# A change to a kernel

A Trainium2 kernel in raw Bass. Each change is traced through the code before it is run; then its result is given, and at the end why.

## The inputs

From the reference program:

~~~python
kernel_name = 'mk_lm_tower_d2_tok_ids768_r4_0ce7c9'
~~~

The reference program's inputs, by name, type and shape:

~~~text
x: int32 [4, 1024]
L0_tok_weight: float32 [192, 50257]
L0_attn_W_qkv: float32 [12, 16, 48]
L0_attn_b_qkv: float32 [12, 48]
L0_attn_W_out: float32 [192, 192]
L0_attn_b_out: float32 [192]
L0_ffn_router_w: float32 [192, 8]
L0_ffn_router_b: float32 [8]
L0_ffn_w1: float32 [8, 192, 512]
L0_ffn_w2: float32 [8, 192, 512]
L0_ffn_w3: float32 [8, 512, 192]
L1_attn_w_qkv: float32 [576, 192]
L1_attn_b_qkv: float32 [576]
L1_attn_w_proj: float32 [192, 192]
L1_attn_b_proj: float32 [192]
L1_attn_projection: float32 [64, 16]
L1_ffn_w_router: float32 [8, 192]
L1_ffn_expert_bias: float32 [8]
L1_ffn_Wg: float32 [8, 384, 192]
L1_ffn_Wu: float32 [8, 384, 192]
L1_ffn_Wd: float32 [8, 192, 384]
L1_ffn_sg: float32 [384, 192]
L1_ffn_su: float32 [384, 192]
L1_ffn_sd: float32 [192, 384]
~~~

## The kernel

This version passes the check below. Parts that the changes do not touch are left out, as marked.

~~~python
from contextlib import ExitStack, contextmanager
import numpy as np
import concourse.bass as bass
from concourse import mybir
F32 = mybir.dt.float32
BF16 = mybir.dt.bfloat16
I32 = mybir.dt.int32
U32 = mybir.dt.uint32
ALU = mybir.AluOpType
ACT = mybir.ActivationFunctionType
AX = mybir.AxisListType
P = 128
D = 192
DB = D - P
B, S = 4, 1024
T = B * S
NT = T // P
CT = 4
CHUNK = CT * P
TB = S // P
H, HD = 12, 16
GH = 4
NG = H // GH
GD = GH * HD
# ... lines 25 to 27 left out
PARTS = 3
Q_STACK = (0, 0, 1, 1, 0, 2)
K_STACK = (0, 1, 0, 1, 2, 0)
MAIN = DB // HD
LEAST = -3.0e38
MAX_ROW = (len(Q_STACK) - MAIN) * HD
# ... lines 34 to 36 left out
START = 1
CHUNKS = NT // CT
# ... lines 39 to 41 left out
class Semaphores:
# ... lines 43 to 55 left out
    def make_ready(self, eng):
        for sem in self.waiting:
            eng.sem_inc(sem, START)
# ... lines 59 to 61 left out
def numbered(names, n):
    return [f"{name}{i}" for name in names.split() for i in range(n)]
class Chain:
    def __init__(self, eng, sem, per_turn=0, turn=0):
        self.eng, self.sem, self.base, self.n, self.per_turn = eng, sem, turn * per_turn, 0, per_turn
    def __call__(self, ins):
        self.n += 1
        ins.then_inc(self.sem, 1)
        self.eng.wait_ge(self.sem, START + self.base + self.n)
def sems(new_sem, names):
    return {n: new_sem(n) for n in names.split()}
def layer_norm_stats(nc, dve, link, tiles, stats, mv, var_eps, var_ready):
    dve.nop(nofuse=True)
    for j, tile in enumerate(tiles):
# ... lines 76 to 82 left out
def layer_norm_apply(nc, link, tiles, normed, mv, var_eps, std, tmp):
    link(nc.vector.reciprocal(tmp, std))
    link(nc.vector.tensor_tensor(tmp, tmp, var_eps, ALU.mult))
    link(nc.vector.tensor_tensor(tmp, tmp, std, ALU.add))
    link(nc.vector.tensor_scalar(tmp, tmp, 0.5, None, ALU.mult))
    link(nc.vector.reciprocal(tmp, tmp))
    for j, tile in enumerate(tiles):
        last = nc.vector.tensor_scalar(normed[:, j, :], tile, mv[:, j, 0:1], tmp[:, j:j + 1],
                                       ALU.subtract, ALU.mult)
# ... lines 92 to 102 left out
def main_rows_of(odd):
    return slice(odd * DB, (odd + 1) * DB)
def rest_rows_of(odd):
    return slice(odd * DB, odd * DB + MAX_ROW + 1)
def load_stack(eng, s, b, g, which, odd):
    main, rest, order = ((s.q_main, s.q_rest, Q_STACK), (s.k_main, s.k_rest, K_STACK))[which]
    for k, part in enumerate(order):
        stack, row = (main, odd * DB + k * HD) if k < MAIN else (rest, odd * DB + (k - MAIN) * HD)
        src = s.qk_parts[which, part, bass.ds(b * D + g * GD, GD), :].rearrange("(s u r) t -> u r s t", u=2, r=HD)
        eng.dma_start(stack[row:row + HD, g, :, :], src[odd]).then_inc(s.loaded[g], 16)
STACK_LOADS = 4 * len(Q_STACK)
def load_stacks(eng, s, b, g):
# ... lines 115 to 120 stand in the diff
        def sb(name, shape, dt=F32):
            return ctx.enter_context(nc.sbuf_tensor("ep_" + name, shape, dt))
        h, v_nat, ps = s.h, s.v_nat, s.psum
        ids = sb("ids", [P, NT], I32)
        w_a = sb("w_a", [P, 2, P])
        w_b = sb("w_b", [DB, P])
        wv_a = sb("wv_a", [P, D])
        wv_b = sb("wv_b", [DB + 1, D])
        bias = sb("bias", [P, 3])
        first_root = sb("first_root", [P, 1])
        stats = sb("stats", [P, 2, CT, 6])
        mv = sb("mv", [P, 2, CT, 2])
        var_eps = sb("var_eps", [P, 2, CT])
        std = sb("std", [P, 2, CT])
        tmp = sb("tmp", [P, 2, CT])
        xn = sb("xn", [P, 2, CT, D])
        xt_a = sb("xt_a", [P, 2, CHUNK])
        xt_b = sb("xt_b", [DB + 1, 2, CHUNK])
        rest = sb("rest", [P, 2, 3, CHUNK])
# ... lines 140 to 147 stand in the diff
        @block.gpsimd
        def _(pool):
            nc.gpsimd.memset(s.ident[:], 0.0).then_inc(m["ep_pool_link"], 1)
            pool.wait_ge(m["ep_pool_link"], START + 1)
            nc.gpsimd.affine_select(out=s.ident[:], in_=s.ident[:], compare_op=ALU.not_equal, fill=1.0, base=0,
                                    pattern=[[-1, P]], channel_multiplier=1).then_inc(m["ep_ident"], 1)
            pool.wait_ge(m["ep_ids"], START + 16)
            GATHERED_AHEAD = 3
            for chunk in range(-GATHERED_AHEAD, NT // CT):
                for t in range((chunk + GATHERED_AHEAD) * CT, min((chunk + GATHERED_AHEAD + 1) * CT, NT)):
                    if t >= TB:
                        pool.wait_ge(gathered[t % TB], 16 * (t // TB))
# ... lines 160 to 170 stand in the diff
            for dst, src in ((w_a[:], a["w0_qk_a"]), (w_b[:], a["w0_qk_b"]), (wv_a[:], a["w0_v"][0:P, :]),
                             (wv_b[:], a["w0_v"][P:D + 1, :]), (bias[:], a["b0_qk"])):
# ... lines 173 to 187 stand in the diff
                            sp.wait_ge(two["sent"][w], START + 64)
                    if 0 <= early < 4:
                        load_stack(sp, s, 0, 0, early // 2, early % 2)
        @block.vector
        def _(dve):
            nc.vector.memset(xt_b[DB:DB + 1, :, :], 1.0).then_inc(m["ep_ones"], 1)
            def norm(c):
                k, u = divmod(c, 2)
# ... lines 196 to 199 left out
                layer_norm_stats(nc, dve, link, tiles, stats[:, u], mv[:, u], var_eps[:, u], two["var"][u])
                return link, tiles
            def normalise(c, link, tiles):
                k, u = divmod(c, 2)
                dve.wait_ge(two["std"][u], START + k + 1)
                dve.wait_ge(two["xt_ps"][u], START + k)
                layer_norm_apply(nc, link, tiles, xn[:, u], mv[:, u], var_eps[:, u], std[:, u],
                                 tmp[:, u]).then_inc(two["xn"][u], 1)
# ... lines 208 to 226 stand in the diff
            nc.scalar.activation(first_root[:], s.ident[:, 0:1], ACT.Sqrt)
            act.wait_ge(m["ep_weights"], START + 80)
            act.wait_ge(m["ep_ones"], START + 1)
            def root(c):
                k, u = divmod(c, 2)
                act.wait_ge(two["var"][u], START + k + 1)
                nc.scalar.activation(std[:, u], var_eps[:, u], ACT.Sqrt).then_inc(two["std"][u], 1)
            def copy_xt(c):
                k, u = divmod(c, 2)
                act.wait_ge(two["xt_ps"][u], START + k + 1)
                act.wait_ge(two["v_ps"][u], START + 2 * k)
                nc.scalar.copy(xt_a[:, u, :], ps[:, PS_XA, :]).then_inc(two["xt"][u], 1)
                nc.scalar.copy(xt_b[0:DB, u, :], ps[0:DB, PS_XB, :]).then_inc(two["xt"][u], 1)
            def high(c, r):
                k, u = divmod(c, 2)
                act.wait_ge(m["ep_qk_ps"], START + 3 * c + r + 1)
                act.wait_ge(two["sent"][u], START + 64 * k)
                nc.scalar.activation(parts[:, u, r, 0, :], ps[:, PS_QK + r, :], ACT.Identity,
                                     bias=bias[:, r:r + 1]).then_inc(two["high"][u], 1)
            def middle(c, r):
                act.wait_ge(m["ep_rest"], START + 3 * c + r + 1)
                nc.scalar.copy(parts[:, c % 2, r, 1, :], rest[:, c % 2, r, :]).then_inc(two["middle"][c % 2], 1)
            def copy_v(c, half):
                k, u = divmod(c, 2)
                act.wait_ge(two["v_ps"][u], START + 2 * k + half + 1)
# ... lines 252 to 258 left out
            for c in range(CHUNKS):
                for r in range(3):
                    high(c, r)
                    if r == 0 and c + 2 < CHUNKS:
                        root(c + 2)
                middle(c, 0)
                if c + 1 < CHUNKS:
                    copy_xt(c + 1)
                middle(c, 1)
                copy_v(c, 0)
                middle(c, 2)
                copy_v(c, 1)
        @block.tensor
        def _(pe):
# ... lines 273 to 275 left out
            def transpose(c):
                k, u = divmod(c, 2)
                pe.wait_ge(two["xn"][u], START + k + 1)
                if c:
                    k0, u0 = divmod(c - 1, 2)
                    pe.wait_ge(two["xt"][u0], START + 2 * (k0 + 1))
                for j in range(CT):
                    nc.tensor.transpose(ps[:, PS_XA, j * P:(j + 1) * P], xn[:, u, j, 0:P], s.ident[:])
                    last = nc.tensor.transpose(ps[0:DB, PS_XB, j * P:(j + 1) * P], xn[:, u, j, P:D], s.ident[:])
                last.then_inc(two["xt_ps"][u], 1)
            transpose(0)
            for c in range(CHUNKS):
                k, u = divmod(c, 2)
                pe.wait_ge(two["xt"][u], START + 2 * (k + 1))
# ... lines 290 to 299 left out
                for half in range(2):
                    pe.wait_ge(m["ep_v_left"], START + 2 * c)
                    for j in range(2):
                        toks = slice((2 * half + j) * P, (2 * half + j + 1) * P)
# ... lines 304 to 306 left out
                    last.then_inc(two["v_ps"][u], 1)
def softmax_attention(nc, a, s):
    with ExitStack() as ctx:
# ... lines 310 to 320 left out
        v_ext = sb("v_ext", [P, NG, TB, GH, W])
        probs = sb("probs", [P, 2, GH, HALF])
        out_t = sb("out_t", [P, 2, HALF])
        half_max = sb("half_max", [P, NG, GH, TB, 2])
        row_max = sb("row_max", [P, NG, GH, TB])
        max_rows = sb("max_rows", [GH * TB, NG, P], BF16)
# ... lines 327 to 331 left out
        max_dram = nc.dram_tensor("max_rows_dram", [NG, GH * TB, P], BF16, kind="Internal").ap()
        def per_group(name):
            return [new_sem(f"sa_{name}{g}") for g in range(NG)]
# ... lines 335 to 345 left out
        GROUPS = B * NG
# ... lines 347 to 355 left out
        before = pairs_of(0, 0, PAIRS) + pairs_of(1, 0, 2) + ["rows"] + pairs_of(1, 2, AHEAD)
# ... lines 357 to 376 left out
        place = {u: i for i, u in enumerate(order)}
# ... lines 378 to 380 left out
            r, k = turn(place[unit])
            return ring_free[r], START + k + 1
        def load_max(sp, g, b):
            sp.dma_start(max_dram[g], max_rows[:, g, :]).then_inc(max_stored[g], 16)
            sp.wait_ge(max_stored[g], START + 16 * (b + 1))
            rows = max_dram[g].rearrange("(o s u k) t -> u o s (k t)", o=1, u=2, k=TB)
            for odd in range(2):
                row = odd * DB + MAX_ROW
# ... lines 389 to 396 stand in the diff
            sp.wait_ge(rows_taken, START + 1)
            load_max(sp, 0, 0)
            for n in range(GROUPS - 1):
                b, g = divmod(n, NG)
                sp.wait_ge(*taken(("rows", n + 1)))
                load_max(sp, (n + 1) % NG, (n + 1) // NG)
                if b + 1 < B:
                    sp.wait_ge(scores_done[g], START + 2 * STEPS * (b + 1))
                    for u in range(2):
                        sp.wait_ge(s.parts_sent[u], START + 4 * 16 * (b + 2))
                    load_stacks(sp, s, b + 1, g)
        @block.gpsimd
        def _(pool):
# ... lines 410 to 414 left out
            for odd in range(2):
                row = odd * DB + MAX_ROW
                nc.gpsimd.memset(k_rest[row:row + 1, :, :, :], 1.0).then_inc(ones_row, 1)
# ... lines 418 to 433 left out
            def extend_v(n):
                b, g = divmod(n, NG)
                pool.wait_ge(pv_done[g], START + STEPS * b)
                src = v_nat[:, b * TB:(b + 1) * TB, g * GD:(g + 1) * GD]
                nc.gpsimd.tensor_copy(v_ext[:, g, :, :, 0:HD], src.rearrange("p t (s d) -> p t s d", s=GH)
                                      ).then_inc(v_ready[g], 1)
            def divide(n, half):
                b, g = divmod(n, NG)
# ... lines 442 to 447 left out
            for n in range(NG):
                extend_v(n)
            router_constants()
            for n in range(GROUPS):
                for half in range(2):
                    divide(n, half)
                if n + NG < GROUPS:
                    extend_v(n + NG)
            pool.wait_ge(out_done, START + 2 * GROUPS)
        @block.vector
        def _(dve):
            def maximum(unit, r, k):
                n, hd, qt, half = unit[1:]
                dve.wait_ge(ring_full[r], START + k + 1)
                nc.vector.tensor_reduce(half_max[:, n % NG, hd, qt, half:half + 1], ps[:, 4 + r, :], AX.X,
                                        ALU.max).then_inc(ring_free[r], 1)
            def combine(n, written):
                for sem, count in written:
                    dve.wait_ge(sem, count)
                g = n % NG
# ... lines 468 to 487 left out
            newest = {n: max(i for i, u in enumerate(order) if u[:2] == ("max", n)) for n in range(1, GROUPS)}
            combine_at = {min(newest[n] + SLOTS, place[("rows", n)]): n for n in newest}
            invert_at = {place[u] + 2 * PER: u[1:] for u in order if u[0] == "out"}
            for i, unit in enumerate(order):
# ... lines 492 to 503 left out
        def _(act):
            def exps(n, st):
                b, g = divmod(n, NG)
                for pair in range(2):
                    act.wait_ge(scores_done[g], START + 2 * STEPS * b + 2 * st + pair + 1)
                    if pair == 0 and (n > 0 or st >= 2):
                        pn, pst = (n, st - 2) if st >= 2 else (n - 1, STEPS + st - 2)
                        act.wait_ge(pv_done[pn % NG], START + STEPS * (pn // NG) + pst + 1)
                    nc.scalar.activation(probs[:, st % 2, 2 * pair:2 * pair + 2, :], ps[:, 2 * pair:2 * pair + 2, :],
                                         ACT.Exp, scale=SCALE0).then_inc(exp_done[g], 1)
            def copy_out(n, half):
                act.wait_ge(pv_done[n % NG], START + STEPS * (n // NG) + TB * (half + 1))
# ... lines 516 to 521 left out
            def take_rows(n, r, k):
                act.wait_ge(ring_full[r], START + k + 1)
                if n >= NG:
                    act.wait_ge(max_stored[n % NG], START + 16 * (n // NG))
                nc.scalar.activation(max_rows[:, n % NG, :], ps[0:GH * TB, 4 + r, 0:P], ACT.Identity, scale=-1.0
# ... lines 527 to 552 left out
            for i, (n, st) in enumerate(steps):
# ... lines 554 to 563 left out
        def _(pe):
            def scores(n, st, pair):
                b, g = divmod(n, NG)
# ... lines 567 to 570 left out
                if (n, st) != (0, 0):
                    pn, pst = (n, st - 1) if st else (n - 1, STEPS - 1)
                    pe.wait_ge(exp_done[pn % NG], START + 2 * STEPS * (pn // NG) + 2 * pst + pair + 1)
                keys, queries = slice(kt * P, (kt + 1) * P), slice(half * HALF, (half + 1) * HALF)
# ... lines 575 to 583 left out
            def produce(unit, r, k):
                kind, n = unit[0], unit[1]
                b, g = divmod(n, NG)
# ... lines 587 to 607 left out
            def times_v(n, st):
                b, g = divmod(n, NG)
# ... lines 610 to 619 left out
            def differences_of(i, n, p, qt):
# ... lines 621 to 629 left out
                bank, queries = 4 * (i % 2), slice(qt * P, (qt + 1) * P)
# ... lines 631 to 657 left out
            for i, (n, st) in enumerate(steps):
# ... lines 659 to 667 left out
def close_attention(nc, a, s):
    with ExitStack() as ctx:
# ... lines 670 to 675 left out
        rows_ta = sb("rows_ta", [P, 2, CHUNK])
        rows_tb = sb("rows_tb", [DB + 1, 2, CHUNK])
        x2_t = sb("x2_t", [P, 2, 2, CHUNK])
# ... lines 679 to 681 left out
        std = sb("std", [P, 2, CT])
        tmp = sb("tmp", [P, 2, CT])
        weights = s.out_weights
# ... lines 685 to 687 left out
        rows_act, var, std_done, x2_act, x2_dve, added = (new_sem("ca_" + n) for n in (
            "rows_act", "var", "std", "x2_act", "x2_dve", "added"))
        block = ctx.enter_context(nc.Block(no_gpsimd_drain=True))
        PS_A, PS_B, PS_O, PS_XA, PS_XB, PS_L = 0, 1, 2, 4, 5, 6
        def tiles_of(c, first=0, n=CT):
            return slice(c * CT + first, c * CT + first + n)
        def x2_cols(u, w, rows_of=slice(0, P), j=0, n=CHUNK):
            return x2_t[rows_of, u, w, j:j + n]
        @block.sync
        def _(sp):
            for dst, src in s.expert_weights:
                sp.dma_start(dst, src).then_inc(s.experts_loaded, 16)
# ... lines 700 to 708 left out
        def _(dve):
# ... lines 710 to 712 left out
            def copy_x2(c):
# ... lines 714 to 716 left out
                rows_of = slice(0, DB)
# ... lines 718 to 723 left out
            for c in range(CHUNKS):
# ... lines 725 to 734 left out
                layer_norm_stats(nc, dve, link, tiles, stats[:, u], mv[:, u], var_eps[:, u], var)
                dve.wait_ge(std_done, START + c + 1)
                layer_norm_apply(nc, link, tiles, attn[:, tiles_of(c), :], mv[:, u], var_eps[:, u], std[:, u],
# ... lines 738 to 743 left out
        def _(act):
# ... lines 745 to 757 left out
            for c in range(CHUNKS):
# ... lines 759 to 762 left out
                act.wait_ge(var, START + c + 1)
                nc.scalar.activation(std[:, c % 2], var_eps[:, c % 2], ACT.Sqrt).then_inc(std_done, 1)
            copy_x2(CHUNKS - 1)
        @block.tensor
        def _(pe):
            pe.wait_ge(weights, START + 64)
            pe.wait_ge(ones, START + 2)
            def transposes(src, bank_a, bank_b):
                for j in range(CT):
                    nc.tensor.transpose(ps[:, bank_a, j * P:(j + 1) * P], src[:, j, 0:P], s.ident[:])
                    last = nc.tensor.transpose(ps[0:DB, bank_b, j * P:(j + 1) * P], src[:, j, P:D], s.ident[:])
# ... lines 774 to 784 left out
            def project_out(c):
# ... lines 786 to 789 left out
                for half in range(2):
                    for j in range(2):
                        toks = slice((2 * half + j) * P, (2 * half + j + 1) * P)
# ... lines 793 to 796 left out
            def compute_logits(c):
# ... lines 798 to 802 left out
                for j in range(CT):
                    dst = ps[:, PS_L, j * E:(j + 1) * E]
                    rows_of = slice(0, RB)
                    nc.tensor.matmul(dst, x2_cols(u, 0, slice(0, P), j * P, P), wr_a[:], start=True, stop=False)
# ... lines 807 to 820 left out
class SharedExpert:
    PARTS = F1 // P
    LOADS = 6
    def __init__(self, a, sb, new_sem, work):
        self.xt = sb("xt", [P, 2, T])
# ... lines 826 to 829 left out
        self.silu, self.up, self.g = (work[:, i * 2 * CHUNK:(i + 1) * 2 * CHUNK].rearrange("p (u c) -> p u c", u=2)
                                      for i in range(3))
        self.y = work[:, 6 * CHUNK:6 * CHUNK + CT * D]
# ... lines 833 to 847 left out
def shared_up(nc, pe, s, n):
    sh, ps = s.shared, s.psum
    chunk, f = divmod(n, sh.PARTS)
    gate, up = (ps[:, bank, :] for bank in sh.banks(n)[:2])
    x = [sh.xt[:, w, chunk * CHUNK:(chunk + 1) * CHUNK] for w in range(2)]
    cols = slice(f * P, (f + 1) * P)
    LOW, HIGH = slice(0, DB), slice(DB, P)
    pe.wait_ge(*sh.multiplied(n))
    nc.tensor.matmul(gate, sh.up_a[:, 0, cols], x[0], start=True, stop=False)
    nc.tensor.matmul(up, sh.up_a[:, 1, cols], x[1], start=True, stop=False)
    nc.tensor.matmul(gate, sh.up_b[HIGH, cols], x[1][HIGH], start=False, stop=True).then_inc(sh.gate_ps, 1)
    nc.tensor.matmul(up, sh.up_b[LOW, cols], x[0][LOW], start=False, stop=True).then_inc(sh.up_ps, 1)
def shared_down(nc, pe, s, n):
    sh, ps = s.shared, s.psum
    chunk, f = divmod(n, sh.PARTS)
    y = sh.banks(n)[2]
    if f == 0:
        pe.wait_ge(sh.y_copied, START + 2 * chunk)
# ... lines 866 to 883 left out
def shared_add(nc, dve, s, chunk):
    sh, ps = s.shared, s.psum
    y = sh.banks(chunk * sh.PARTS)[2]
    dve.wait_ge(sh.down_done, START + sh.PARTS * (chunk + 1))
    for half in range(2):
        tiles = s.h[:, chunk * CT + 2 * half:chunk * CT + 2 * half + 2, :]
# ... lines 890 to 894 left out
def route(nc, a, s, layer, k_top):
    with ExitStack() as ctx:
# ... lines 897 to 952 left out
        def _(sp):
            if layer == 1:
                sp.dma_start(bias[:], a["b1_expert"]).then_inc(m["bias"], 16)
                for dst, src in s.expert_weights:
                    sp.dma_start(dst, src).then_inc(s.experts_loaded, 16)
            s.semaphores.make_ready(sp)
        @block.gpsimd
        def _(pool):
# ... lines 961 to 968 left out
            def add_y(chunk):
                sh = s.shared
                pool.wait_ge(sh.y_copied, START + 2 * (chunk + 1))
# ... lines 972 to 1012 left out
        def _(act):
# ... lines 1014 to 1020 left out
            def copy_y(chunk):
                sh = s.shared
                act.wait_ge(sh.down_done, START + sh.PARTS * (chunk + 1))
                act.wait_ge(sh.y_added, START + chunk - CHUNK0)
# ... lines 1025 to 1048 left out
        def _(dve):
# ... lines 1050 to 1054 left out
            nc.vector.tensor_tensor(shifted[:], s.logits[:], over(top[:].unsqueeze(2), te),
                                    ALU.subtract).then_inc(m["shifted"], 1)
# ... lines 1057 to 1110 left out
            if layer == 0:
                for u in range(2):
                    dve.wait_ge(s.x_saved[u], START + 16 * B)
# ... lines 1114 to 1147 left out
def experts(nc, a, s, layer, k_top, x_tokens, y_rows, out):
    with ExitStack() as ctx:
# ... lines 1150 to 1161 left out
        xt = sb("xt", [P, 2, 2, P])
# ... lines 1163 to 1185 left out
        def _(pool):
# ... lines 1187 to 1209 left out
            for u in range(2):
                pool.wait_ge(s.x_saved[u], START + 16 * B)
# ... lines 1212 to 1226 left out
        def _(sp):
# ... lines 1228 to 1239 left out
            if layer == 0:
                for dst, src in s.relu_loads(a):
                    sp.dma_start(dst, src).then_inc(s.relu_weights, 16)
                for dst, src in s.out_loads(a, 1):
                    sp.dma_start(dst, src).then_inc(s.out_weights, 16)
# ... lines 1245 to 1256 left out
        def _(act):
            def copy_x(k):
                act.wait_ge(x_ps, START + k + 1)
                act.wait_ge(up_ps, START + 2 * k)
                nc.scalar.copy(xt[:].rearrange("p u v c -> p (u v c)"), ps[:, PS_X, :]).then_inc(xt_done, 1)
# ... lines 1262 to 1289 left out
        def _(dve):
# ... lines 1291 to 1296 left out
            def take_y(k, u):
# ... lines 1298 to 1300 left out
                nc.vector.tensor_copy(to_rows[:, u:u + 1], s.slot_rows[:, bass.ds(2 * k + u, 1)]).then_inc(y_done, 1)
# ... lines 1302 to 1353 left out
            for n in behind:
                shared_product(nc, dve, s, n)
                chunk, f = divmod(n, SharedExpert.PARTS)
# ... lines 1357 to 1367 left out
        def _(pe):
# ... lines 1369 to 1388 left out
            def half_rows(k):
                pe.wait_ge(xt_done, START + k + 1)
                pe.wait_ge(w_b_done, START + 2 * (k + 1))
                for u in range(2):
                    if not isinstance(k, int) or k > 0:
                        pe.wait_ge(g_done, START + 2 * (k - 1) + u + 1)
                    for c in range(FC):
                        cols = slice(c * P, (c + 1) * P)
# ... lines 1397 to 1451 left out
def relu_attention_and_close(nc, a, s, y_rows):
    with ExitStack() as ctx:
# ... lines 1454 to 1475 left out
        std = sb("std", [P, 2, CT])
        tmp = sb("tmp", [P, 2, CT])
        xn = sb("xn", [P, 2, CT, D])
        xt = sb("xt", [P, 2, 2, CHUNK])
# ... lines 1480 to 1504 left out
        weights, out_weights = s.relu_weights, s.out_weights
        (halved, zeroed, chain, mixing, mixed, mixed_first, var, ln_std, normed, xt_full, xt_done, accumulated, ctx_copied,
         context_ready) = (new_sem("ra_" + n) for n in (
             "halved", "zeroed", "chain", "mixing", "mixed", "mixed_first", "var", "std", "normed", "xt_full", "xt",
# ... lines 1509 to 1527 left out
        closing = [("ct", B - 1, 0)]
# ... lines 1529 to 1533 left out
        for n, unit in enumerate(order + closing):
# ... lines 1535 to 1544 left out
        def _(sp):
            def load_rows(c):
# ... lines 1547 to 1550 left out
                sp.dma_start(rows[:, c % 2], y_rows[c * CHUNK:(c + 1) * CHUNK, :].rearrange("(t p) d -> p t d", p=P)
# ... lines 1552 to 1555 left out
            for dst, src in sh.loads:
                sp.dma_start(dst, src).then_inc(sh.loaded, 16)
# ... lines 1558 to 1563 left out
        def _(pool):
            def close_experts(c):
                u = c % 2
                pool.wait_ge(landed[u], START + 16 * (c // 2 + 1))
                chunk = slice(c * CT, (c + 1) * CT)
                nc.gpsimd.tensor_copy(rounded[:], rows[:, u]).then_inc(mixing, 1)
                pool.wait_ge(mixing, START + 2 * (c - 2) + 1)
                nc.gpsimd.tensor_tensor(rows[:, u], rounded[:], s.gate[:, 0, chunk].unsqueeze(2).to_broadcast([P, CT, D]),
                                        ALU.mult).then_inc(mixing, 1)
                pool.wait_ge(mixing, START + 2 * (c - 2) + 2)
                nc.gpsimd.tensor_tensor(h[:, chunk, :], h[:, chunk, :], rows[:, u], ALU.add).then_inc(mixed, 1)
# ... lines 1575 to 1580 left out
        def _(dve):
# ... lines 1582 to 1585 left out
            def close_experts(c):
                dve.wait_ge(landed[c % 2], START + 16)
                chunk = slice(c * CT, (c + 1) * CT)
                link(nc.vector.tensor_copy(rounded_first[:], rows[:, c % 2]))
                link(nc.vector.tensor_tensor(rows[:, c % 2], rounded_first[:], s.gate[:, 0, chunk].unsqueeze(2).to_broadcast(
                    [P, CT, D]), ALU.mult))
                nc.vector.tensor_tensor(h[:, chunk, :], h[:, chunk, :], rows[:, c % 2], ALU.add).then_inc(mixed_first, 1)
            def tiles_of(c):
                return [h[:, c * CT + j, :] for j in range(CT)]
            def statistics(c):
# ... lines 1596 to 1601 left out
                layer_norm_stats(nc, dve, link, tiles_of(c), stats[:, u], mv[:, u], var_eps[:, u], var)
            def normalise(c):
# ... lines 1604 to 1607 left out
                layer_norm_apply(nc, link, tiles_of(c), xn[:, u], mv[:, u], var_eps[:, u], std[:, u],
# ... lines 1609 to 1632 left out
            def read_context(b):
# ... lines 1634 to 1637 left out
                halves = [(lo, slice(lo * M_FEAT, (lo + 1) * M_FEAT), slice(lo * HD, (lo + 1) * HD)) for lo in range(HEADS)]
                for lo, part, cols in halves:
                    last = nc.vector.tensor_copy(k_sums[part], got[part, 1, :, cols])
                link(last)
                for lo, part, cols in halves:
# ... lines 1643 to 1645 left out
                for lo, part, cols in halves:
                    for p in range(PH):
                        at = (HEADS * p + lo) * V1
                        nc.vector.tensor_copy(context[part, :, p, at + HD:at + V1], k_sums[part, p::PH, 0:1])
                        last = nc.vector.tensor_tensor(context[part, :, p, at:at + HD], got[part, 0, p::PH, cols],
# ... lines 1651 to 1692 left out
            read_context(B - 1)
# ... lines 1694 to 1711 left out
        def _(act):
            nc.scalar.activation(first_root[:], s.ident[:, 0:1], ACT.Sqrt)
            def root(c):
                u = c % 2
                act.wait_ge(var, START + c + 1)
                nc.scalar.activation(std[:, u], var_eps[:, u], ACT.Sqrt).then_inc(ln_std, 1)
            def copy_xt(c, w):
                act.wait_ge(xt_full, START + 2 * c + w + 1)
                nc.scalar.copy(xt[:, c % 2, w, :], ps[:, PS_X, :]).then_inc(xt_done, 1)
# ... lines 1721 to 1735 left out
            def copy_rows(c):
                if c >= 2:
                    act.wait_ge(*full(("po", c - 2, 1)))
                for i, dst in enumerate((rows_ta[:, c % 2, :], rows_tb[0:DB, c % 2, :])):
# ... lines 1740 to 1742 left out
            def copy_x2(c):
                for w in range(2):
                    unit = ("x2", c, w)
                    act.wait_ge(*full(unit))
                    nc.scalar.copy(sh.xt[:, w, c * CHUNK:(c + 1) * CHUNK], ps[:, bank(unit), :]
# ... lines 1748 to 1803 left out
        def _(pe):
# ... lines 1805 to 1808 left out
            def transpose(c, w):
                pe.wait_ge(normed, START + c + 1)
                pe.wait_ge(xt_done, START + 2 * c + w)
                for j in range(CT):
                    last = nc.tensor.transpose(ps[:, PS_X, j * P:(j + 1) * P], xn[:, c % 2, j, w * DB:w * DB + P],
                                               s.ident[:])
                last.then_inc(xt_full, 1)
            def project_qk(c):
# ... lines 1817 to 1820 left out
                x = [xt[:, c % 2, w, :] for w in range(2)]
                nc.tensor.matmul(dst[0], w_full[:, 0, :], x[0], start=True, stop=False)
                nc.tensor.matmul(dst[1], w_full[:, 1, :], x[1], start=True, stop=False)
                nc.tensor.matmul(dst[0], w_half[HIGH, 0, :], xt[HIGH, c % 2, 1, :], start=False, stop=True
                                 ).then_inc(ring_full[bank(units[0])], 1)
                nc.tensor.matmul(dst[1], w_half[LOW, 1, :], xt[LOW, c % 2, 0, :], start=False, stop=True
                                 ).then_inc(ring_full[bank(units[1])], 1)
                nc.tensor.matmul(dst[2], w_half[HIGH, 2, :], xt[HIGH, c % 2, 1, :], start=True, stop=False)
                nc.tensor.matmul(dst[2], w_full[:, 2, :], x[0], start=False, stop=True
                                 ).then_inc(ring_full[bank(units[2])], 1)
            def project_v(c):
# ... lines 1832 to 1834 left out
                for n in range(2):
                    cols = slice(n * D, (n + 1) * D)
                    e, o = slice(2 * n * P, (2 * n + 1) * P), slice((2 * n + 1) * P, (2 * n + 2) * P)
                    nc.tensor.matmul(even[:, cols], xt[:, c % 2, 0, e], wv_full[:, 0, :], start=True, stop=False)
                    nc.tensor.matmul(odd[:, cols], xt[:, c % 2, 1, o], wv_full[:, 1, :], start=True, stop=False)
                    last = [nc.tensor.matmul(even[:, cols], xt[HIGH, c % 2, 1, e], wv_half[HIGH, :],
                                             start=False, stop=True),
                            nc.tensor.matmul(odd[:, cols], xt[LOW, c % 2, 0, o], wv_half[LOW, :],
# ... lines 1843 to 1845 left out
            def of_pair(p, k):
                if p < PA:
                    rows_of = slice(p * R, (p + 1) * R)
                    return rows_of, feat_a[rows_of, p * P:(p + 1) * P], 1 if k else 0
                i = p - PA
                rows_of = slice(k * DB + i * R, k * DB + (i + 1) * R)
# ... lines 1852 to 1860 left out
            def k_features(c):
                for r in range(3):
                    pe.wait_ge(*left(("qk", c, r)))
                for pairs in (range(PA), range(PA, PAIRS)):
                    claim([("kf", c, p) for p in pairs])
                    for j in range(CT):
                        toks = slice(j * P, (j + 1) * P)
# ... lines 1868 to 1874 left out
            def accumulate(c):
                b, u = divmod(c, 2)
# ... lines 1877 to 1884 left out
                for j in range(CT):
                    first, final = u == 0 and j == 0, u == 1 and j == CT - 1
                    toks = slice(j * P, (j + 1) * P)
# ... lines 1888 to 1903 left out
            def outputs(c):
                b, u = divmod(c, 2)
# ... lines 1906 to 1908 left out
                for i in range(2):
                    unit = ("out", c, i)
                    claim([unit])
                    for j in range(2):
                        toks = slice((2 * i + j) * P, (2 * i + j + 1) * P)
                        for p in range(PAIRS):
                            half, n = divmod(p, PH)
# ... lines 1916 to 1919 left out
            def transpose_tiles(src, units, cols):
                claim(units)
                for j in range(CT):
                    for unit, part in zip(units, cols):
                        ins = nc.tensor.transpose(ps[0:part.stop - part.start, bank(unit), j * P:(j + 1) * P],
                                                  src[:, j, part], s.ident[:])
                        if j == CT - 1:
                            ins.then_inc(ring_full[bank(unit)], 1)
            def transpose_rows(c):
                for i in range(2):
                    pe.wait_ge(*left(("out", c, i)))
                transpose_tiles(attn[:, c % 2 * CT:(c % 2 + 1) * CT, :], close_units(c, ["rows"]),
                                (slice(0, P), slice(P, D)))
            def transpose_x2(c):
                pe.wait_ge(x2_done, START + c + 1)
                transpose_tiles(x2[:, c % 2], close_units(c, ["x2"]), (slice(0, P), slice(DB, D)))
            def project_out(c):
                if c == 0:
                    pe.wait_ge(out_weights, START + 128)
# ... lines 1939 to 1941 left out
                for i in range(2):
                    unit = ("po", c, i)
                    claim([unit])
                    for j in range(2):
                        toks = slice((2 * i + j) * P, (2 * i + j + 1) * P)
# ... lines 1947 to 1950 left out
            def compute_logits(c):
# ... lines 1952 to 1955 left out
                for j in range(CT):
                    toks = slice(c * CHUNK + j * P, c * CHUNK + (j + 1) * P)
                    dst = ps[:, bank(unit), j * E:(j + 1) * E]
                    nc.tensor.matmul(dst, sh.xt[:, 0, toks], wr_a[:], start=True, stop=False)
                    last = nc.tensor.matmul(dst, sh.xt[HIGH, 1, toks], wr_b[HIGH], start=False, stop=True)
# ... lines 1961 to 1993 left out
            pe.wait_ge(ctx_copied, START + B)
            shared_up(nc, pe, s, 0)
            turn_context(B - 1)
# ... lines 1997 to 2021 left out
class Stores:
# ... lines 2023 to 2029 left out
    def relu_loads(self, a):
        wq, wv = a["w1_qk"], a["w1_v"]
        LOW, HIGH = slice(0, DB), slice(DB, P)
# ... lines 2033 to 2042 left out
    def out_loads(self, a, layer):
        w, router = a[f"w{layer}_out"], a[f"w{layer}_router"]
        low = self.wr_b[DB:P] if layer else self.wr_b[0:DB + 1]
        return ((self.wo_a[:], w[0:P, :]), (self.wo_b[:], w[P:D + 1, :]), (self.wr_a[:], router[0:P, :]),
                (low, router[P:, :]))
class RouterConstants:
    def __init__(self, sb):
        self.expert_up = sb("expert_up", [P, E])
        self.block = sb("block_f", [P, blocks_of(2)])
        self.slot = sb("slot_f", [P, P])
        self.row_up = sb("row_up", [P, 2 * NT])
# ... lines 2054 to 2064 stand in the diff
             + ["sa_" + n for n in ("inv_done", "out_done", "v_init", "ones_row", "constants", "negated", "lowest",
                                    "differences", "plain", "relus", "joined", "rows_turned", "rows_taken")],)
CLOSE = (["ca_" + n for n in ("ones", "chain", "rows_ps", "rows_act", "out_ps", "var", "std", "x2", "x2_ps", "x2_act",
                              "x2_dve", "logits_ps", "logits", "added")],)
def route_names(layer):
    return ([f"ro{layer}_{n}" for n in ("chain", "shifted", "exps", "chosen", "ranks", "bias", "blocks_found",
                                        "lanes_set", "tiles_set", "slots_found", "table")],)
def experts_names(layer):
    names = [f"ex{layer}_{n}" for n in ("x_ps", "xt", "half", "gate_ps", "silu", "up_ps", "g", "y_ps", "y", "w_a",
                                        "w_b", "tokens_taken")]
    if layer == 1:
        names += numbered("ex_landed", 4) + ["ex_mixed", "ex_out_stored", "ex_mixing", "ex_gates"]
    return names, numbered(f"ex{layer}_x_landed ex{layer}_y_scattered", 2)
RELU = (["ra_" + n for n in ("halved", "zeroed", "chain", "mixing", "mixed", "mixed_first", "var", "std", "normed",
                             "xt_full", "xt", "accumulated", "ctx_copied", "context_ready")]
        + ["rc_" + n for n in ("ones", "chain", "var", "std", "x2")] + numbered("ra_landed", 2)
        + numbered("ra_ring_full ra_ring_free", 6),)
# ... lines 2082 to 2095 left out
def tower(nc, a, out):
    with ExitStack() as ctx:
# ... lines 2098 to 2111 left out
        s.qk_parts = scratch("qk_parts", [2, PARTS, B * D, S], BF16)
        s.x_tokens = [scratch(f"x_tokens{i}", [T, D]) for i in range(2)]
        y_rows = [scratch(f"y_rows{i}", [(i + 1) * T + 2 * P, D]) for i in range(2)]
        s.out_tiles(sb)
        s.router = RouterConstants(sb)
        s.relu_tiles(sb)
        sem = s.semaphores = Semaphores(nc)
        lasting = sem.take(LASTING)
        sem.following = sem.take(*EMBED)
        engines = (nc.sync, nc.scalar, nc.vector, nc.tensor)
        for n, started in enumerate(lasting + sem.waiting):
            engines[n % len(engines)].sem_inc(started, START)
# ... lines 2124 to 2130 stand in the diff
              nc.sbuf_tensor("k_main", [P, NG, GH // 2, S], BF16) as s.k_main,
              nc.sbuf_tensor("k_rest", [P, NG, GH // 2, S], BF16) as s.k_rest,
              nc.sbuf_tensor("qk_split", [P, 2, 3, PARTS, CHUNK], BF16) as s.qk_split):
            sem.ahead(*ATTENTION)
            embed_and_project(nc, a, s)
            sem.ahead(*CLOSE)
            softmax_attention(nc, a, s)
        with expert_weights(nc, a, s, 0):
            sem.ahead(*route_names(0))
            close_attention(nc, a, s)
            sem.ahead(*experts_names(0))
            route(nc, a, s, 0, 1)
            sem.ahead(*RELU)
            experts(nc, a, s, 0, 1, s.x_tokens[0], y_rows[0], out)
        with ExitStack() as layer:
            def shared_sb(name, shape):
                return layer.enter_context(nc.sbuf_tensor("sh_" + name, shape, F32))
            s.work = shared_sb("work", [P, H * CHUNK])
            s.shared = SharedExpert(a, shared_sb, sem, s.work)
            free = s.work[:, 6 * CHUNK + CT * D:]
# ... lines 2151 to 2156 left out
            s.x_saved = [sem(f"x1_saved{u}") for u in range(2)]
            sem.ahead(*route_names(1))
            relu_attention_and_close(nc, a, s, y_rows[0])
            with expert_weights(nc, a, s, 1):
                sem.ahead(*experts_names(1))
                route(nc, a, s, 1, 2)
                sem.ahead()
                experts(nc, a, s, 1, 2, s.x_tokens[1], y_rows[1], out)
        nc.clear_and_free_semaphores(sem.stage + lasting)
        nc.all_engine_barrier()
def _layouts(x, L0_tok_weight, L0_attn_W_qkv, L0_attn_b_qkv, L0_attn_W_out, L0_attn_b_out, L0_ffn_router_w,
# ... lines 2168 to 2176 left out
    for hd in range(H):
        at = slice(hd * HD, (hd + 1) * HD)
# ... lines 2179 to 2219 left out
def kernel(**inputs):
# ... lines 2221 to 2229 left out
    return r.results[0]["out"].reshape(B, S, D)
~~~

## The check

Each version is built for the chip and then run in the instruction-level simulator with its race detector on. The run must end, and the outputs must be finite and agree with the reference within bounds. A version can fail by a data race, a semaphore race, a deadlock, NaN or inf, wrong values, a read of memory that it has not written, or a refusal by the build. The simulator fills memory that was never written with NaN and refuses most reads of bytes that still belong to an earlier tile. The race detector takes semaphore waits and drains, with what follows from them, as order. Queue order serves between TensorE's matmuls and transposes, except in the row-tile case below; on another engine it does not order a compute instruction's write after an earlier compute instruction's read, whatever the distance. It also counts as data races, when nothing orders them, two engines on one PSUM bank and 32-partition quadrant, reads included; two matmuls from different row tiles of one tiling mode into one bank and quadrant; and two Pool instructions in which different Q7 cores both read or both write the same 16 partitions, the cores being counted from each operand's start partition. A wait on an engine's compute instruction covers its earlier compute instructions. Most reads of SBUF or PSUM bytes last written under another tensor's name are refused, padding included.

## Change 1, to the kernel above

~~~diff
--- before.py
+++ after.py
@@ -115,6 +115,16 @@
     for which in range(2):
         for odd in range(2):
             load_stack(eng, s, b, g, which, odd)
+def send_parts(sp, s, b, u):
+    sp.wait_ge(s.parts_low[u], START + 2 * (b + 1))
+    sp.wait_ge(s.parts_last_low[u], START + b + 1)
+    cols = slice(u * CHUNK, (u + 1) * CHUNK)
+    for r, (src, which, row) in enumerate(((slice(0, P), 0, 0), (slice(0, P), 1, 0),
+                                           (slice(0, DB), 0, P), (slice(DB, P), 1, P))):
+        n = src.stop - src.start
+        dst = s.qk_parts[which, :, bass.ds(b * D + row, n), cols]
+        sp.dma_start(dst.rearrange("c r t -> r c t"),
+                     s.qk_split[src, u, min(r, 2), :, :]).then_inc(s.parts_sent[u], 16)
 def embed_and_project(nc, a, s):
     with ExitStack() as ctx:
         new_sem = s.semaphores
@@ -140,8 +150,8 @@
         parts = s.qk_split
         m = sems(new_sem, "ep_ids ep_weights ep_ones ep_ident ep_qk_ps ep_v_left ep_link ep_pool_link ep_rest")
         two = {n: [new_sem(f"ep_{n}{u}") for u in range(2)] for n in
-               ("var", "std", "xn", "xt_ps", "xt", "v_ps", "high", "middle", "low")}
-        two["sent"] = s.parts_sent
+               ("var", "std", "xn", "xt_ps", "xt", "v_ps", "high", "middle")}
+        two["sent"], two["low"], two["last_low"] = s.parts_sent, s.parts_low, s.parts_last_low
         gathered = [new_sem(f"ep_gathered{t}", start=0) for t in range(TB)]
         block = ctx.enter_context(nc.Block(no_gpsimd_drain=True))
         PS_XA, PS_XB, PS_QK, PS_V = 0, 1, 2, 5
@@ -160,11 +170,12 @@
                     pool.indirect_dma_start(out=h[:, t, :], out_offset=None, in_=a["table"],
                                             in_offset=bass.IndirectOffsetOnAxis(ap=ids[:, t:t + 1], axis=0)
                                             ).then_inc(gathered[t % TB], 16)
-                for r in range(3 if chunk >= 0 else 0):
+                for r in range(2 if chunk >= 0 else 0):
                     k, u = divmod(chunk, 2)
                     pool.wait_ge(two["middle"][u], START + 3 * k + r + 1)
                     nc.gpsimd.tensor_tensor(parts[:, u, r, 2, :], rest[:, u, r, :], parts[:, u, r, 1, :],
                                             ALU.subtract).then_inc(two["low"][u], 1)
+            pool.wait_ge(two["low"][1], START + 2 * B)
         @block.sync
         def _(sp):
             sp.dma_start(ids[:], a["ids"]).then_inc(m["ep_ids"], 16)
@@ -173,15 +184,8 @@
                 sp.dma_start(dst, src).then_inc(m["ep_weights"], 16)
             s.semaphores.make_ready(sp)
             for b in range(B):
-                for u in range(2):
-                    sp.wait_ge(two["low"][u], START + 3 * (b + 1))
-                    cols = slice(u * CHUNK, (u + 1) * CHUNK)
-                    for r, (src, which, row) in enumerate(((slice(0, P), 0, 0), (slice(0, P), 1, 0),
-                                                           (slice(0, DB), 0, P), (slice(DB, P), 1, P))):
-                        n = src.stop - src.start
-                        dst = s.qk_parts[which, :, bass.ds(b * D + row, n), cols]
-                        sp.dma_start(dst.rearrange("c r t -> r c t"),
-                                     parts[src, u, min(r, 2), :, :]).then_inc(two["sent"][u], 16)
+                for u in range(2 if b + 1 < B else 1):
+                    send_parts(sp, s, b, u)
                     early = 2 * b + u - 3
                     if early == 0:
                         for w in range(2):
@@ -208,19 +212,30 @@
             def remainder(c, r):
                 k, u = divmod(c, 2)
                 dve.wait_ge(two["high"][u], START + 3 * k + r + 1)
-                dve.wait_ge(two["low"][u], START + 3 * k)
+                if r < 2:
+                    dve.wait_ge(two["low"][u], START + 2 * k)
+                else:
+                    dve.wait_ge(two["last_low"][u], START + k)
                 nc.vector.scalar_tensor_tensor(rest[:, u, r, :], ps[:, PS_QK + r, :], bias[:, r:r + 1],
                                                parts[:, u, r, 0, :], ALU.add, ALU.subtract).then_inc(m["ep_rest"], 1)
+            def last_low(c):
+                k, u = divmod(c, 2)
+                dve.wait_ge(two["middle"][u], START + 3 * k + 3)
+                nc.vector.tensor_tensor(parts[:, u, 2, 2, :], rest[:, u, 2, :], parts[:, u, 2, 1, :],
+                                        ALU.subtract).then_inc(two["last_low"][u], 1)
             dve.wait_ge(m["ep_weights"], START + 80)
             for c in range(2):
                 normalise(c, *norm(c))
             for c in range(CHUNKS):
                 following = norm(c + 2) if c + 2 < CHUNKS else None
                 remainder(c, 0)
+                if c:
+                    last_low(c - 1)
                 remainder(c, 1)
                 if following:
                     normalise(c + 2, *following)
                 remainder(c, 2)
+            last_low(CHUNKS - 1)
         @block.scalar
         def _(act):
             act.wait_ge(m["ep_ident"], START + 1)
@@ -389,8 +404,9 @@
                 sp.dma_start(q_rest[row:row + 1, g, :, :], rows[odd]).then_inc(max_loaded[g], 16)
         @block.sync
         def _(sp):
-            for g in range(1, NG):
-                load_stacks(sp, s, 0, g)
+            load_stacks(sp, s, 0, 1)
+            send_parts(sp, s, B - 1, 1)
+            load_stacks(sp, s, 0, 2)
             for dst, src in s.out_loads(a, 0):
                 sp.dma_start(dst, src).then_inc(s.out_weights, 16)
             s.semaphores.make_ready(sp)
@@ -2054,11 +2070,11 @@
         self.lane = sb("lane", [P, 1])
         self.all_ones = sb("all_ones", [P, P])
         self.before_me = sb("before_me", [P, P])
-LASTING = (numbered("stacks_loaded", NG) + numbered("ep_sent x0_saved x1_saved", 2) + ["out_weights", "relu_weights"]
+LASTING = (numbered("stacks_loaded", NG) + numbered("ep_sent ep_low ep_last_low x0_saved x1_saved", 2) + ["out_weights", "relu_weights"]
            + ["experts0_loaded", "experts1_loaded"]
            + ["sh_" + n for n in ("loaded", "gate_ps", "up_ps", "silu", "up_left", "g", "down", "y_copied", "y_added")])
 EMBED = (["ep_" + n for n in ("ids", "weights", "ones", "ident", "qk_ps", "v_left", "link", "pool_link", "rest")]
-         + numbered("ep_var ep_std ep_xn ep_xt_ps ep_xt ep_v_ps ep_high ep_middle ep_low", 2),
+         + numbered("ep_var ep_std ep_xn ep_xt_ps ep_xt ep_v_ps ep_high ep_middle", 2),
          numbered("ep_gathered", TB))
 ATTENTION = (numbered("sa_max_stored sa_max_loaded sa_v_ready sa_scores_done sa_exp_done sa_pv_done sa_max_done", NG)
              + numbered("sa_ring_full sa_ring_free", 3) + numbered("sa_out_copied", 2)
@@ -2124,7 +2140,8 @@
         nc.all_engine_barrier()
         s.out_weights, s.relu_weights = sem("out_weights"), sem("relu_weights")
         s.loaded = [sem(f"stacks_loaded{g}") for g in range(NG)]
-        s.parts_sent = [sem(f"ep_sent{u}") for u in range(2)]
+        s.parts_sent, s.parts_low, s.parts_last_low = (
+            [sem(f"ep_{n}{u}") for u in range(2)] for n in ("sent", "low", "last_low"))
         with (nc.sbuf_tensor("v_nat", [P, NT, D], F32) as s.v_nat,
               nc.sbuf_tensor("q_main", [P, NG, GH // 2, S], BF16) as s.q_main,
               nc.sbuf_tensor("q_rest", [P, NG, GH // 2, S], BF16) as s.q_rest,
~~~

### Trace

1. Hunks in order.
 - `send_parts`: new helper on SP. It waits `parts_low[u]` and `parts_last_low[u]`, then issues four DMAs from `s.qk_split` to `s.qk_parts`, each adding 16 to `parts_sent[u]`.
 - `two`: "low" leaves the stage names. `low` and `last_low` become lasting semaphores.
 - Pool: the loop over r goes from 3 to 2, and a closing wait on `low[1]` is added.
 - SP in embed: it sends through the helper, seven sends instead of eight.
 - DVE: `remainder` waits split by r. New `last_low(c)` writes `parts[:, u, 2, 2, :]`.
 - SP in softmax: the eighth send goes between the stack loads of groups 1 and 2.
 - `LASTING`, `EMBED` and `tower`: names and handles.

2. Names. `numbered("... ep_low ep_last_low ...", 2)` gives ep_low0, ep_low1, ep_last_low0 and ep_last_low1. The tower builds `f"ep_{n}{u}"` for "sent", "low" and "last_low", the same strings. EMBED loses ep_low, and `two` no longer requests it there. LASTING grows from 22 to 26 names and EMBED falls from 35 to 33. EMBED 33, the 42 ATTENTION names printed and 26 lasting make 101, below the 256 on the core that the Trainium skill's overview gives, of which some are reserved. The START increments loop over `lasting + sem.waiting`, so the new ones receive theirs before the barrier. The body of `Semaphores` is left out.

3. Counts. Per chunk c=(k,u), Pool adds 2 to `low[u]` and DVE adds 1 to `last_low[u]`.
 - Send b=0 waits START+2 and START+1. Send b=3 waits START+8 and START+4.
 - Each u has four chunks, so the totals are exactly 8 and 4.
 - Pool's closing wait START+2*B is START+8 for u=1, reached by its own last subtraction.
 - Pool alone increments `low`, and DVE alone increments `last_low`.
 All targets are reachable, each by one engine's increments.

4. Operands of `last_low`. `nc.vector.tensor_tensor(parts[:, u, 2, 2, :], rest[:, u, 2, :], parts[:, u, 2, 1, :], ALU.subtract)` has an fp32 and a bf16 input and a bf16 output, all SBUF, 128 partitions by 512. Both inputs start at partition 0, so the different-quadrant hazard of the Trainium skill's Vector page does not arise. It is the arithmetic Pool did before on the same shapes, so the split into three parts keeps its meaning.

5. Does `last_low` read its inputs too early? `rest[:, u, 2]` was written by DVE in `remainder(c, 2)`, and the skill's Vector page warns that a same-engine read after write needs a semaphore. For c=0: `remainder(0,2)` brings `ep_rest` to START+3, Act's `middle(0,2)` waits START+3 and brings `middle[0]` to START+3, and `last_low(0)` waits START+3*0+3. That chain orders both `rest` and part 1. For c=7, k=3, the wait is START+12, Act's last middle increment. Both reads are ordered.

6. Is `rest[:, u, 2]` overwritten before its readers finish? At c=2, `remainder(2,2)` waits `last_low[0] >= START+1`, completion of `last_low(0)`. That instruction had already waited for Act's `middle(0,2)`, the other reader. For r=0,1 the wait `low[0] >= START+2` covers both Pool subtractions of chunk 0. At c=7 the targets are START+6 and START+3, the work of chunk 5. The changed multiplier matches the changed count.

7. Are the `parts` slots reused safely? `high(2, r)` waits `sent[0] >= START+64`. Those DMAs were issued after SP waited `low[0]` START+2 and `last_low[0]` START+1, so the Act, Pool and DVE accesses to slot 0 precede them. `last_low(2)` overwrites part 2 after `middle(2,2)`, which sits behind that same Act wait. The DMA reads are finished by then.

8. Could the later placing of `last_low` form a cycle? For c=1, DVE runs `norm(3)`, `remainder(1,0)`, `last_low(0)`. `remainder(1,0)` needs `high(1,0)`, which follows `middle(0,2)` and `copy_v(0,1)` in Act's order, so the new wait adds no dependency. Of the sends, `high(1,0)` needs only `sent[1] >= START`. Next, `high(2,0)` needs send 0, which needs `last_low(0)`, already issued behind `remainder(1,0)`. In the middle, `high(5,0)` needs send 3, which needs `last_low(3)`, placed after `remainder(4,0)`. That needs `high(4,0)`, send 2 and `last_low(2)`: the chain always steps down. Pool waits for `middle` as before, and the last `last_low(7)` follows `remainder(7,2)` with no peer waiting on later DVE work. Part of PE's loop is left out, but no PE-facing wait is moved behind something not already required.

9. SP in embed. `range(2 if b + 1 < B else 1)` gives u=0,1 for b=0..2 and u=0 for b=3. `early` is 0 at (1,1) and 3 at (3,0), so the four early loads of group 0 survive. The dropped trip has early=4 and loads nothing. The wait for both `sent` at START+64 still precedes the first load.

10. Lifetime at the end of embed. SP formerly waited for the last Pool work, and that wait left with the eighth send. The block has `no_gpsimd_drain=True`, so Pool could still be reading `rest`. Its new `pool.wait_ge(two["low"][1], START + 2 * B)` holds it until its last subtraction completes; DVE's `last_low(7)` is under the ordinary block end. No reader of `rest` outlives the tile.

11. The send inside softmax. `s.qk_split`, the DRAM scratch and the three semaphore pairs all outlive embed. It writes batch 3, columns 512..1023, while the neighbouring loads read batch 0: disjoint. `load_stacks(sp, s, 3, g)` first waits `parts_sent[u] >= START+256` at b=2, which includes this send. The same wait ensures the DMA has finished reading `qk_split` before that tile is released. The earlier 192 on `sent[1]` were confirmed by Act's `high(7, r)`, so no other batch of DMAs shares the count. Its waits on `low` and `last_low` depend only on the finished block, so group 2's loads cannot be blocked. Any aliasing of `qk_split` in softmax's omitted lines is not shown.

12. Weighing. No fault follows from the printed lines. The riskiest new access is DVE's `last_low` reading `rest[:, u, 2]` that DVE itself wrote, closed by `dve.wait_ge(two["middle"][u], START + 3 * k + 3)` through Act's `ep_rest` wait. The next is Pool's end of block, closed by its own wait. The version is expected to pass with unchanged values.

Verdict before the run: it passes the check (chance of passing: 90 in 100).

### Result

The version passed the check. It also gave the right result on a Trainium2 chip.

## Why change 1 passed

A near version failed with a data race:

~~~text
RaceCondition: Single-core race (core 0)
WRITE(sa_probs) without proper synchronization with prior op READ(ep_rest) which is Pool instruction #54, but this WRITE is only synchronized with Pool instructions through #53.
Prior Instruction I-269 :  PL TensorTensor wait:S[ep_middle1]>=11 out=[dt.bfloat16@qk_split_set+5632:[[9216, 128], [1, 512]]] in=[dt.float32@ep_rest_set+1536:[[3072, 128], [1, 512]], dt.bfloat16@qk_split_set+5120:[[9216, 128], [1, 512]]] op=AluOpType.subtract  update:S[ep_low1]++1
[cut]
~~~

From that version to this one:

~~~diff
--- before.py
+++ after.py
@@ -176,4 +176,5 @@
                     nc.gpsimd.tensor_tensor(parts[:, u, r, 2, :], rest[:, u, r, :], parts[:, u, r, 1, :],
                                             ALU.subtract).then_inc(two["low"][u], 1)
+            pool.wait_ge(two["low"][1], START + 2 * B)
         @block.sync
         def _(sp):
~~~

The easiest place to break was the end of the embedding block. The old SP code waited for `two["low"][u]` before every send, the eighth included. `range(2 if b + 1 < B else 1)` now drops that send from the block, and its wait reappears only inside `softmax_attention`, on SP. With `no_gpsimd_drain=True`, Pool may still be reading `ep_rest` when the next stage reuses those bytes.

The near version lacked only `pool.wait_ge(two["low"][1], START + 2 * B)`. Its message names a write of `sa_probs` against Pool #54's read of `ep_rest`, ordered only through #53. That read waits `ep_middle1` >= 11, which is START + 3*3 + 0 + 1: chunk 7, r=0. The write is likely an activation into `probs`; its instruction is not printed. SP's later wait on `parts_low[1]` does not hold that write back.

The added wait is for START+8, the total of two Pool subtractions in each of four odd chunks. It therefore holds Pool until the last one completes, and a wait on an engine's compute instruction covers its earlier compute instructions. The rule, from the check's text and the message, is that the detector counts waits and drains as order, so reused bytes need the old reader's completion ordered before the new write.

The trace in hindsight. The forecast was right. Step 10 decided it: it saw that the wait "left with the eighth send", tied this to `no_gpsimd_drain=True`, and closed it with the new Pool wait. The near version's message confirms that this wait is needed. Step 12 ranked that place second, behind the `last_low` read. Step 10's "under the ordinary block end" rests on builder behaviour that is not printed; the clean run shows only that the detector found no race there. Step 8 leaned on partly left-out PE code and step 11 left aliasing of `qk_split` open. The run found no hang or race in either, and the chip result was right.

To carry over. When a send and its semaphore wait move from one block into the next, and the block is opened with `no_gpsimd_drain=True`, check that the Pool engine's last reads of block-local tiles are still waited for before the block ends.
